# A change to a kernel

A Trainium2 kernel in raw Bass. Each change is traced through the code before it is run; then its result is given, and at the end why.

## The inputs

From the reference program:

~~~python
kernel_name = 'mk_adaln_d1_jaxref_r4_8fd093'
~~~

The reference program's inputs, by name, type and shape:

~~~text
L0_attn_x: float32 [4, 2048, 256]
L0_attn_Wq_down: float32 [256, 1024]
L0_attn_Wk_down: float32 [256, 1024]
L0_attn_Wv_down: float32 [256, 1024]
L0_attn_Wq_up_c: float32 [64, 8]
L0_attn_Wq_up_e: float32 [64, 8]
L0_attn_Wk_up_c: float32 [64, 8]
L0_attn_Wk_up_e: float32 [64, 8]
L0_attn_Wv_up: float32 [64, 16]
L0_attn_Wc: float32 [256, 256]
L0_ffn_gate_w: float32 [12, 256]
L0_ffn_expert_bias: float32 [12]
L0_ffn_w1: float32 [8, 512, 256]
L0_ffn_w2: float32 [8, 256, 512]
L0_c: float32 [4, 256]
L0_wmod: float32 [256, 1536]
~~~

## The kernel

This version passes the check below. Parts that the changes do not touch are left out, as marked.

~~~python
from contextlib import ExitStack
import numpy as np
import concourse.bass as bass
from concourse import mybir
ALU = mybir.AluOpType
ACT = mybir.ActivationFunctionType
F32 = mybir.dt.float32
BF16 = mybir.dt.bfloat16
I32 = mybir.dt.int32
U32 = mybir.dt.uint32
AX_X = mybir.AxisListType.X
P = 128
B, T, C = 4, 2048, 256
H, L, DH = 16, 64, 16
KC = C // P
NTOK = B * T
NT = NTOK // P
TT = T // P
BLK = 512
NB = NTOK // BLK
TPB = BLK // P
BPS = T // BLK
# ... lines 23 to 27 left out
QB = 256
NJ = T // QB
COMBOS = [(0, 0), (0, 1), (1, 0), (1, 1), (0, 2), (2, 0)]
SROWS = 16 * len(COMBOS)
MROWS = 3
E, EZ, F = 8, 4, 512
ET = E + EZ
FC = F // P
PARTS = [16, 24, 24]
FIRST = [sum(PARTS[:p]) for p in range(len(PARTS))]
NPARTS = len(PARTS)
NTH = NT // 2
SLOTS = [2 * n + E for n in PARTS]
HT = max(SLOTS) + 2
SCATTERING = 8
EARLY, AHEAD = 6, 3
NFILL = 12
ZR = [-(-(n + 2) // NFILL) for n in SLOTS]
NBP = 2
CE = C + 2 + 2 * NBP
TRASH = [FIRST[1] * P, FIRST[2] * P, 0]
BATCHES = [list(range(FIRST[p] // TT, (FIRST[p] + PARTS[p] - 1) // TT + 1)) for p in range(NPARTS)]
FLIGHT = 3
# ... lines 51 to 57 stand in the diff
class Steps:
    def __init__(self, eng, sem):
        self.eng, self.sem, self.base, self.n = eng, sem, 0, 0
    def at(self, base):
        self.base, self.n = base, 0
    def mark(self, ins):
        self.n += 1
        ins.then_inc(self.sem, 1)
    def wait(self):
        self.eng.wait_ge(self.sem, self.base + self.n)
    def link(self, ins):
        self.mark(ins)
        self.wait()
def wide(ap, dim, n):
    shape = list(ap.shape)
    shape[dim] = n
    return ap.broadcast_to(shape)
def staged(eng, *stages, peeled=0):
    def turn(b, j):
        for lag, stage in stages:
            at = (b, j - lag) if j >= lag else (b - 1, j - lag + BPS)
            if not isinstance(b, int) or 0 <= at[0] < B:
                stage(*at)
    for j in range(BPS):
        turn(0, j)
    with eng.Fori(1, B - peeled) as b:
        for j in range(BPS):
            turn(b, j)
    for b in range(B - peeled, B):
        for j in range(BPS):
# ... lines 88 to 90 left out
def build(nc, a, out):
    d, retired = {}, []
    with ExitStack() as ctx:
# ... lines 94 to 105 left out
        def sb(name, shape, dt=F32):
            return ctx.enter_context(nc.sbuf_tensor(name, shape, dt))
        ps = ctx.enter_context(nc.psum_tensor("ps", [P, 8, 512], F32))
        k = {
# ... lines 110 to 118 left out
            "bias": sb("bias", [P, ET]),
# ... lines 120 to 122 left out
        first = {n: [ctx.enter_context(nc.semaphore(f"f_{n}{j}")) for j in range(XB)] for n in "ox"}
        with ExitStack() as c2:
# ... lines 125 to 130 left out
            attention(nc, a, d, k, ps, g0, first, retired)
        with ExitStack() as c2:
# ... lines 133 to 136 left out
            r["tend"] = c2.enter_context(nc.sbuf_tensor("tend", [P, NPARTS, E], F32))
# ... lines 138 to 148 left out
            w = {"w2t": c2.enter_context(nc.sbuf_tensor("w2t", [P, E, FC, C], F32)),
                 "w1t": k["shared"][:, :, :].rearrange("p q n -> p (q n)").rearrange("p (e c f) -> p e c f", e=E, c=KC)}
            route(nc, a, d, k, r, w, w_in, w_ld, ps, out, scat, first, retired)
# ... lines 152 to 167 left out
def unit_products(pe, k, ps, ks, qs, u, at):
    i, c, h0, nh, w = UNITS[u]
    o, diag = unit_view(ps, u, at), c == i // 4
    for h in range(nh):
        first = w > 256 or h % (512 // w) == 0
        ins = pe.matmul(o[:, h, :], qs[0:SROWS, h0 + h, i * P:(i + 1) * P], ks[0:SROWS, h0 + h, 512 * c:512 * c + w],
                        start=first, stop=not diag, skip_group_check=w <= 256)
# ... lines 175 to 188 left out
def project(nc, a, d, k, ps, g0, retired):
    with ExitStack() as ctx:
        def sb(name, shape, dt=F32):
            return ctx.enter_context(nc.sbuf_tensor(name, shape, dt))
        def sem(name):
            retired.append(ctx.enter_context(nc.semaphore("p_" + name)))
            return retired[-1]
# ... lines 196 to 199 left out
        xin = sb("xin", [P, BPS, TPB, C])
        stats, mv = sb("stats", [P, TPB, 6]), sb("mv", [P, TPB, 2])
        std, rstd = sb("std", [P, TPB]), sb("rstd", [P, TPB])
        h_t = sb("h_t", [P, 2, KC, BLK])
        raw = sb("raw", [P, 2, 2, NM, BLK])
        rot, turned = sb("rot", [P, 2, BLK]), sb("turned", [P, 2, 2, BLK])
        parts = sb("parts", [P, 2, 3, 2, NM, BLK], BF16)
        vout = sb("vout", [P, 2, TPB, H, SLOT])
        tab_ld, norm_step, std_done, hn_done, tr_done, ht_done, ones_done = (
            sem(n) for n in ("tab", "norm", "std", "hn", "tr", "ht", "ones"))
        qk_done, v_done, copy_done, vcopy_done, rope_step, cos_done, hi_done, sub_done, mid_done, low_done = (
            sem(n) for n in ("qk", "v", "copy", "vcopy", "rope", "cos", "hi", "sub", "mid", "low"))
        x_ld = [sem(f"x{j}") for j in range(BPS)]
        st_parts = [sem(f"stp{j}") for j in range(2)]
        st_v = [sem(f"stv{j}") for j in range(2)]
        x_v = a["L0_attn_x"].rearrange("b (n j p) c -> b n p j c", p=P, j=TPB)
# ... lines 216 to 230 left out
        ld_c, ld_small, ld_mod, up_zero, ld_up, sig_done, pe_unit, evac, silu_done, row_step, row_st = (
            sem(f"s_{n}") for n in ("c", "small", "mod", "upz", "up", "sig", "pe", "evac", "silu", "row", "rst"))
        ld_down = [sem(f"s_down{x}") for x in range(3)]
        head_set = sem("head")
# ... lines 235 to 241 left out
        with nc.Block() as block:
            @block.sync
            def _(sp):
                def first_x(j):
                    sp.dma_start(xin[:, j, :, :], x_v[0, j]).then_inc(x_ld[j], 16)
# ... lines 247 to 256 left out
                for j in range(1, BPS):
                    first_x(j)
                sp.dma_start(mask_in[:, :], a["mask_qk"]).then_inc(ld_small, 16)
                bias = a["L0_ffn_expert_bias"].rearrange("(o e) -> o e", o=1)
                sp.dma_start(k["bias"][:, :], bias.broadcast_to([P, ET])).then_inc(ld_small, 16)
# ... lines 262 to 266 left out
                def store(b, j):
                    par, tok = j % 2, j * BLK
                    sp.wait_ge(vcopy_done, BPS * b + j + 2)
                    for n in range(TPB):
                        dst = d["v_ones"][bass.ds(b, 1), :, :, TPB * j + n, :]
                        sp.dma_start(dst.rearrange("o g p n -> (o p) g n"),
                                     vout[:, par, n, :, :].rearrange("p (g h) s -> p g (h s)", g=NG)).then_inc(st_v[par], 16)
                    sp.wait_ge(low_done, 2 * (BPS * b + j) + 2 + 4)
                    for x, name in enumerate(("q_parts", "k_parts")):
                        for m in range(NM):
                            for part in range(3):
                                dst = d[name][part, bass.ds(b, 1), :, HD * m:HD * (m + 1), tok:tok + BLK]
                                sp.dma_start(dst.rearrange("o h d t -> (o h) d t"),
                                             parts[:, par, part, x, m, :]).then_inc(st_parts[par], 16)
# ... lines 281 to 289 left out
                for t in range(NB):
                    if t == BPS + 1:
                        for par in range(2):
                            sp.wait_ge(st_parts[par], NPART * BPS // 2 + 1 + NPART * (1 - par))
                    m = t - BPS - 1
# ... lines 295 to 297 left out
                    store(t // BPS, t % BPS)
                for par in range(2):
                    sp.wait_ge(st_parts[par], NPART * NB // 2 + 1)
                    sp.wait_ge(st_v[par], NV * NB // 2 + 1)
# ... lines 302 to 304 left out
            def _(dve):
                def norm(b, j):
                    t = BPS * b + j
                    dve.wait_ge(x_ld[j], 16 * b + 16)
                    for n in range(TPB):
                        ins = dve.bn_stats(stats[:, n, :], xin[:, j, n, :])
                    ins.then_inc(norm_step, 1)
                    dve.wait_ge(norm_step, NORM * t + 1)
                    apart(dve)
                    for n in range(TPB):
                        ins = dve.bn_aggr(mv[:, n, :], stats[:, n, :])
                    ins.then_inc(norm_step, 1)
                def norm_end(b, j):
                    t = BPS * b + j
# ... lines 319 to 324 left out
                    ins.then_inc(hn_done, 1)
                def rotate(b, j):
                    t, par, tok = BPS * b + j, j % 2, j * BLK
# ... lines 328 to 331 left out
                    apart(dve)
                    dve.stream_shuffle(rot[:, :, :], raw[:, par, :, 1, :], [r ^ 1 for r in range(32)]).then_inc(rope_step, 1)
                    dve.wait_ge(rope_step, ROPE * t + 1 + 1)
                    dve.tensor_tensor(rot[:, :, :], rot[:, :, :], wide(sin[:, None, tok:tok + BLK], 1, 2),
# ... lines 336 to 338 left out
                    dve.tensor_tensor(raw[:, par, :, 1, :], turned[:, par, :, :], rot[:, :, :], ALU.add).then_inc(rope_step, 1)
                def split(b, j):
                    t, par = BPS * b + j, j % 2
                    for x in X:
                        dve.wait_ge(hi_done, 2 * t + x + 1)
                        dve.tensor_tensor(raw[:, par, x], raw[:, par, x], parts[:, par, 0, x], ALU.subtract).then_inc(sub_done, 1)
# ... lines 345 to 388 left out
                dve.tensor_scalar(k["ca1"][:, :, :], o[:, KC * B:2 * KC * B], 1.0, None, ALU.add).then_inc(evac, 1)
# ... lines 390 to 399 left out
            def _(pool):
# ... lines 401 to 404 left out
                apart(pool)
                s = Steps(pool, row_step)
                for p0, at in ((32, slice(0, C)), (64, slice(C, 2 * C))):
                    g, sg = rows[p0:p0 + B, at], sgn[p0:p0 + B, at]
                    s.link(pool.tensor_scalar(sg, g, 0.0, 2.0, ALU.is_ge, ALU.mult))
                    s.link(pool.tensor_scalar(sg, sg, -1.0, None, ALU.add))
# ... lines 411 to 413 left out
                s.link(pool.tensor_scalar(rows[64:64 + B, 0:C], rows[64:64 + B, 0:C], 1.0, None, ALU.add))
                pool.wait_ge(tab_ld, 64)
                def turn(b, j):
                    t, par, tok = BPS * b + j, j % 2, j * BLK
                    pool.wait_ge(copy_done, 2 * t + 2 + 2)
                    pool.tensor_tensor(turned[:, par, :, :], raw[:, par, :, 1, :], wide(cos[:, None, tok:tok + BLK], 1, 2),
                                       ALU.mult).then_inc(cos_done, 1)
                def low(b, j):
                    t, par = BPS * b + j, j % 2
                    for x in X:
                        pool.wait_ge(mid_done, 2 * t + x + 1)
                        pool.tensor_tensor(parts[:, par, 2, x], raw[:, par, x], parts[:, par, 1, x],
                                           ALU.subtract).then_inc(low_done, 1)
                staged(pool, (0, turn), (1, low))
                pool.wait_ge(low_done, 2 * NB + 4)
                pool.memset(g0["ks"][SROWS:SROWS + MROWS, :, :], 1.0)
            @block.scalar
            def _(act):
                def norm(b, j):
                    t = BPS * b + j
                    act.wait_ge(norm_step, NORM * t + 2)
                    act.activation(std[:, :], mv[:, :, 1], ACT.Sqrt, bias=k["eps"][:, :]).then_inc(std_done, 1)
                def modulate(b, j):
                    t = BPS * b + j
# ... lines 438 to 440 left out
                    if not isinstance(b, int) or b + 1 < B:
                        nxt = x_v[bass.ds(b + 1, 1), j].rearrange("o p j c -> (o p) j c")
                        act.dma_start(xin[:, j, :, :], nxt).then_inc(x_ld[j], 16)
                    act.wait_ge(v_done, t + 1)
                    apart(act)
                    for c in range(KC):
                        ins = act.activation(h_t[:, j % 2, c, :], hp[:, c, :], ACT.Identity, bias=k["mod"][:, c, bass.ds(b, 1)],
                                             scale=k["ca1"][:, c, bass.ds(b, 1)])
                    ins.then_inc(ht_done, 1)
                def copies(b, j):
                    t, par, n = BPS * b + j, j % 2, 2 * b + j // 2
                    for x in X:
                        act.wait_ge(qk_done, 2 * t + x + 1)
                        act.wait_ge(low_done, 2 * t + x + 1)
                        act.copy(raw[:, par, x], qk[:, NM * x:NM * (x + 1), :]).then_inc(copy_done, 1)
# ... lines 456 to 458 left out
                    act.wait_ge(st_v[par], NV * n + 1)
                    act.copy(vout[:, par, :, :, 0:DH], vp.rearrange("p n (j h s) -> p (n j) h s", h=H, s=DH)).then_inc(vcopy_done, 1)
                def split(b, j):
                    t, par, n = BPS * b + j, j % 2, 2 * b + j // 2
                    act.wait_ge(rope_step, ROPE * t + 3 + 1)
                    act.wait_ge(st_parts[par], NPART * n + 1)
                    for x in X:
                        act.copy(parts[:, par, 0, x], raw[:, par, x]).then_inc(hi_done, 1)
                    for x in X:
                        act.wait_ge(sub_done, 2 * t + x + 1)
                        act.copy(parts[:, par, 1, x], raw[:, par, x]).then_inc(mid_done, 1)
# ... lines 470 to 480 left out
            def _(pe):
                def transposes(b, j):
                    t = BPS * b + j
                    pe.wait_ge(hn_done, t + 1)
# ... lines 485 to 489 left out
                def products(b, j):
                    t, h = BPS * b + j, h_t[:, j % 2]
# ... lines 492 to 570 left out
                pe.wait_ge(copy_done, 2 * NB + 2)
                pe.wait_ge(vcopy_done, NB + 1)
# ... lines 573 to 708 left out
def attention(nc, a, d, k, ps, g0, first, retired):
    with ExitStack() as ctx:
        def sb(name, shape, dt=F32):
            return ctx.enter_context(nc.sbuf_tensor(name, shape, dt))
        def sem(name):
            retired.append(ctx.enter_context(nc.semaphore("a_" + name)))
            return retired[-1]
# ... lines 716 to 739 left out
        for n in range(NIT):
# ... lines 741 to 752 left out
            if n == NIT - 1:
                rest += [("blocks", t, i) for t in range(XB) for i in range(KC + 1)]
# ... lines 755 to 767 left out
        num, x_in = routed_inputs(k)
# ... lines 769 to 779 left out
        ld = [g0["ld"]] + [sem(f"ld{r}") for r in range(1, R)]
        v_ld = [sem(f"v{r}") for r in range(R)]
        red_ready, red_done = g0["red_ready"], g0["red_done"]
        m_ld, ones_ld, neg_done, part_step, mt_done = (sem(n) for n in ("mld", "ones", "neg", "part", "mt"))
        st_ready, exp_done, mask_done, pv_done, o_done, zero_set, zero_st = (
            sem(n) for n in ("str", "exp", "mask", "pv", "o", "zset", "zst"))
        o_st = [sem(f"ost{r}") for r in range(2)]
        den_ld, rec_done, rec_st = (sem(n) for n in ("den", "rec", "rst"))
        sc_ld, sc_done, sc_st = (sem(n) for n in ("scl", "scd", "scs"))
        wc_ld, wc_done, row_ld = (sem(n) for n in ("wc", "wcd", "row"))
# ... lines 790 to 798 left out
        with nc.Block() as block:
            @block.sync
            def _(sp):
# ... lines 802 to 818 left out
                def denominators(n):
# ... lines 820 to 832 left out
                def output(n, J, r):
                    sp.wait_ge(o_done, NJ * n + J + 1 + 2)
                    if J == 1 and n > 0:
                        denominators(n - 1)
# ... lines 837 to 848 left out
                    sp.wait_ge(rec_st, 16 * (n + 1))
                    if n > 0:
                        sp.wait_ge(sc_st, 32 * n)
                    for half in range(2):
                        at = slice(64 * half, 64 * half + 64)
                        inv = d["rden"][n // NG, None, HG * (n % NG):HG * (n % NG + 1), half * SC:(half + 1) * SC]
                        sp.dma_start(scaled[at, :], outputs(n, half)).then_inc(sc_ld, 16)
                        sp.dma_start(inverse[at, :], wide(inv, 0, DH)).then_inc(sc_ld, 16)
                def scaled_back(n):
                    sp.wait_ge(sc_done, 2 * (n + 1))
                    for half in range(2):
                        sp.dma_start(outputs(n, half), scaled[64 * half:64 * half + 64, :]).then_inc(sc_st, 16)
                def piece(b, tile, what, n, i):
                    sp.wait_ge(pv_done, NKT * b + tile + 1 + NPB)
                    if what == "ks":
                        load_keys(sp, d, n, i, ks[n % R], ld[n % R])
                    elif what == "qs":
                        load_queries(sp, d, n, i, qs[n % R], ld[n % R])
                    elif what == "v":
                        load_v(n, n % R, i)
                    elif what == "blocks":
                        if (n, i) == (0, 0):
                            sp.wait_ge(sc_st, 32 * NG)
# ... lines 872 to 878 stand in the diff
                        scaled_back(n)
                    elif what == "fill":
                        if (n, i) == (0, 0):
                            sp.wait_ge(zero_set, 2 + NPARTS)
                        fill(n, i)
                    elif i < KC:
                        rows = a["L0_attn_Wc"][i * P:(i + 1) * P, :].rearrange("(h d) n -> d h n", d=DH)
                        sp.dma_start(k["wc"][:, 0, i, :], rows).then_inc(wc_ld, 16)
                    else:
                        sp.dma_start(k["sbc"][:, :, 0, :], wide(d["ga_rows"][None, :, :], 0, P)).then_inc(wc_ld, 16)
                for i in range(NV):
                    load_v(0, 0, i)
                for what, n, x in course.sp_order:
                    if what == "out":
                        output(n, x, n % R)
                    elif what == "rows":
                        maxima(n, x, n % R)
                        if (n, x) == (0, 1):
                            for r in range(1, R):
                                sp.dma_start(ks[r][SROWS:SROWS + MROWS, :, :], ks[0][SROWS:SROWS + MROWS, :, :]).then_inc(ones_ld, 16)
                    else:
                        piece(n, *PIECES[n][x])
                for r in range(2):
# ... lines 902 to 907 left out
            def _(pool):
                def split(n, q):
                    t, neg, part = NJ * n + q, negm[:, q, :, :], mparts[:, q, :, :, :]
                    pool.wait_ge(neg_done, t + 1)
                    apart(pool)
# ... lines 913 to 916 left out
                    apart(pool)
# ... lines 918 to 921 left out
                def mask(n, b, m):
                    pool.wait_ge(exp_done, NSET * n + of_tile[m][-1] + 1 + NST)
                    apart(pool)
# ... lines 925 to 927 left out
                def weights():
                    pool.wait_ge(wc_ld, 16 * (KC + 1))
                    apart(pool)
# ... lines 931 to 938 left out
                def scale(n, i):
                    at = slice(i * QJ, (i + 1) * QJ)
                    pool.wait_ge(sc_ld, 64 * (n + 1))
                    apart(pool)
# ... lines 943 to 945 left out
                for what, n, x in course.pool_order:
# ... lines 947 to 951 left out
                    else:
                        if (n, x) == (1, DIAG[-KPJ]):
                            weights()
# ... lines 955 to 957 left out
            def _(pe):
# ... lines 959 to 965 left out
                def turn(n, q, at):
                    pe.wait_ge(part_step, PART * (NJ * n + q + 1))
                    pe.wait_ge(red_done, at - NRED + 1)
                    apart(pe)
# ... lines 970 to 1062 left out
def blocks(*stages):
    for s in range(NB + max(lag for lag, _ in stages)):
        for lag, stage in stages:
            if 0 <= s - lag < NB:
                stage(s - lag)
def chain_buffers(ctx, nc):
    n = max(PARTS)
    shapes = {"idxf": 2 * n, "oh": 2 * n * ET, "ohs": E * n, "flags": E * n, "cum": E * n, "rank": E * n, "cnt": E, "base": E,
              "posf": 2 * n, "slot": 2 * n, "wtmp": n}
    bufs = {name: ctx.enter_context(nc.sbuf_tensor("c_" + name, [P, w], F32)) for name, w in shapes.items()}
    bufs["cnt_i"] = ctx.enter_context(nc.sbuf_tensor("c_cnt_i", [P, E], I32))
    return bufs
class Chain:
    def __init__(self, ctx, nc, bufs, p):
# ... lines 1077 to 1085 left out
        self.ohs, self.flags, self.cum, self.rank = (view(x, E * n, "p (e t) -> p e t", e=E) for x in ("ohs", "flags", "cum", "rank"))
        self.cnt, self.cnt_i, self.base, self.wtmp = view("cnt", E), bufs["cnt_i"][:, :], view("base", E), view("wtmp", n)
        self.posf, self.slot = (view(x, 2 * n, "p (c t) -> p c t", c=2) for x in ("posf", "slot"))
    def chosen(self, dve, s, r):
# ... lines 1090 to 1096 left out
        s.link(dve.tensor_tensor(self.ohs[:, :, :].rearrange("p e n -> p n e"), self.oh[:, 0, :, 0:E], self.oh[:, 1, :, 0:E], ALU.add))
# ... lines 1098 to 1102 left out
    def extras(self, dve, s, r):
        t0, t1 = self.t0, self.t0 + self.n
        for lo in range(0, NT, NTH):
            a, b = max(lo, t0), min(lo + NTH, t1)
            if a < b:
                s.mark(dve.tensor_scalar(r["h2"][:, a:b, C], r["spare"][:, a:b], float(2 * P * lo - HT * P), 0.5, ALU.add, ALU.mult))
# ... lines 1109 to 1114 left out
    def zero_weights(self, dve, s, r):
        s.mark(dve.tensor_tensor(r["wz"][:, self.at], r["zero"][:, 0, self.at], r["w12"][:, self.at, 0], ALU.mult))
        s.link(dve.tensor_tensor(self.wtmp[:, :], r["zero"][:, 1, self.at], r["w12"][:, self.at, 1], ALU.mult))
        s.link(dve.tensor_tensor(r["wz"][:, self.at], r["wz"][:, self.at], self.wtmp[:, :], ALU.add))
    def counts(self, pe, r, bank):
        ohs, w = self.ohs[:, :, :].rearrange("p e t -> p (e t)"), self.n * E
        pe.matmul(bank[:, 0:w], r["tri"][:, :], ohs, start=True, stop=True)
        return pe.matmul(bank[:, 256:256 + w], r["ones"][:, :], ohs, start=True, stop=True)
    def ranks(self, dve, s, r, bank):
        p, n, w = self.p, self.n, self.n * E
        cum, rank, cnt, base, tend = self.cum, self.rank, self.cnt, self.base, r["tend"][:, self.p, :]
        flat = "p e t -> p (e t)"
        s.link(dve.tensor_tensor_scan(cum[:, :, :].rearrange(flat), self.flags[:, :, :].rearrange(flat), bank[:, 256:256 + w], 0.0, ALU.mult, ALU.add))
        s.mark(dve.tensor_scalar(self.cnt_i[:, :], cum[:, :, n - 1], float(P - 1), None, ALU.add))
        for c in range(2):
            s.mark(dve.tensor_reduce(r["zero"][:, c, self.at], self.oh[:, c, :, E:ET], AX_X, ALU.add))
        s.link(dve.tensor_tensor(rank[:, :, :].rearrange(flat), bank[:, 0:w], cum[:, :, :].rearrange(flat), ALU.add))
        s.mark(dve.tensor_scalar(self.cnt_i[:, :], self.cnt_i[:, :], 7, None, ALU.arith_shift_right))
        for c in range(2):
            s.mark(dve.scalar_tensor_tensor(self.slot[:, c, :], r["spare"][:, self.at], float(c), r["zero"][:, c, self.at], ALU.add, ALU.mult))
        s.wait()
        s.link(dve.tensor_copy(cnt[:, :], self.cnt_i[:, :]))
        s.link(dve.tensor_tensor_scan(tend, wide(r["ones"][:, 0:1], 1, E), cnt[:, :], 0.0, ALU.mult, ALU.add))
        s.link(dve.tensor_tensor(base[:, :], tend, cnt[:, :], ALU.subtract))
        s.link(dve.scalar_tensor_tensor(rank[:, :, :], wide(base[:, :, None], 2, n), float(P), rank[:, :, :], ALU.mult, ALU.add))
    def positions(self, dve, s, r, pos_done):
        n, rank = self.n, self.rank[:, :, :].rearrange("p e n -> p n e")
        for c in range(2):
            s.mark(dve.tensor_tensor(self.oh[:, c, :, 0:E], rank, self.oh[:, c, :, 0:E], ALU.mult))
        s.wait()
        for c in range(2):
            s.mark(dve.tensor_reduce(self.posf[:, c, :], self.oh[:, c, :, 0:E], AX_X, ALU.add))
        s.wait()
        for c in range(2):
            s.mark(dve.tensor_tensor(r["pos"][c][:, self.at], self.posf[:, c, :], self.slot[:, c, :], ALU.add))
        s.wait()
        dve.nop().then_inc(pos_done, 1)
def tile_table(dve, s, r, p, cmp, eidf, last, turned):
    tend, ht = r["tend"][:, p, :], SLOTS[p] + 2
    for j in range(2):
        s.mark(dve.tensor_scalar(last[:, j:j + 1], tend[:, E - 1:E], float(1 - j), None, ALU.add))
    s.link(dve.tensor_tensor(cmp[:, 0:ht, :], wide(tend[:, None, :], 1, ht), wide(r["iota_t"][:, 0:ht, None], 2, E), ALU.is_le))
    s.mark(dve.tensor_copy(r["npair"][:, p, :], last[:, :]))
    s.link(dve.tensor_reduce(eidf[:, 0:ht], cmp[:, 0:ht, :], AX_X, ALU.add))
# ... lines 1159 to 1161 left out
    s.link(dve.tensor_scalar(r["eidf"][:, p, 0:ht], eidf[:, 0:ht], float(E - 1), None, ALU.min))
    s.link(dve.tensor_copy(r["eid"][:, p, 0:ht], r["eidf"][:, p, 0:ht]))
def scatter_row(pool, d, r, t, c, scat):
    n, p = t - FIRST[part_of[t]], part_of[t]
    if c == 0 and n >= FLIGHT:
        pool.wait_ge(scat[n % FLIGHT], 32 * (n // FLIGHT))
    pool.indirect_dma_start(d[f"slot_x{p}"][:, :], bass.IndirectOffsetOnAxis(ap=r["pos"][c][:, t:t + 1], axis=0),
                            r["h2"][:, t, :], None).then_inc(scat[n % FLIGHT], 16)
def scatter_tile(pool, d, r, t, scat):
    for c in range(2):
        scatter_row(pool, d, r, t, c, scat)
def scattered(pool, p, scat):
    for q in range(FLIGHT):
        pool.wait_ge(scat[q], 32 * len(range(q, PARTS[p], FLIGHT)))
def load_weights(sp, a, w_in, w_ld, e, m):
    if m == 0:
        sp.dma_start(w_in[:, e % 2, 0, :].rearrange("p (f c) -> p f c", f=FC),
                     a["L0_ffn_w1"].rearrange("e (f p) c -> e p f c", p=P)[e]).then_inc(w_ld[0][e % 2], 16)
    else:
        sp.dma_start(w_in[:, e % 2, 1, :].rearrange("p (c f) -> p c f", c=KC),
                     a["L0_ffn_w2"].rearrange("e (c p) f -> e p c f", p=P)[e]).then_inc(w_ld[1][e % 2], 16)
def routed_inputs(k):
    return (k["shared"][:, 0, :].rearrange("p (x k b) -> p x k b", x=XB, k=KC),
            k["shared"][:, 1, :].rearrange("p (x j c) -> p x j c", x=XB, j=TPB))
def load_outputs(sp, d, num, t, c, o_ld):
# ... lines 1187 to 1194 stand in the diff
            return ctx.enter_context(nc.sbuf_tensor(name, shape, dt))
        def sem(name):
# ... lines 1197 to 1210 stand in the diff
            sem(n) for n in ("mult", "mod", "tr", "ht", "lg", "lgb", "top", "topi"))
        pc = [ps[:, 2 * j:2 * j + 2, :].rearrange("p n (j c) -> p (n j) c", j=2) for j in range(2)]
        pd = ps[:, 4:6, :].rearrange("p n (j c t) -> p (n j) c t", j=2, c=KC)
        pl = ps[:, 6, 0:TPB * ET].rearrange("p (j e) -> p j e", j=TPB)
        m_v = out.rearrange("b (n j p) c -> (b n) p j c", p=P, j=TPB)
        HK = H // KC
        bufs = chain_buffers(ctx, nc)
        chains = [Chain(ctx, nc, bufs, p) for p in range(NPARTS)]
        cmp, eidf = hn[:, :, :].rearrange("p j c -> p (j c)")[:, 0:HT * E].rearrange("p (t e) -> p t e", e=E), sb("eidf_all", [P, HT])
        last, turned = sb("last", [P, 2]), sb("turned_at", [P, HT])
        wt_done, wt_copy = sem("wtr"), sem("wtc")
        c_ld, cstep, oh_done, cnt_mm, pos_done, w_dif, w_sig = (sem(n) for n in ("c", "cstep", "oh", "cnt", "pos", "dif", "sig"))
        ext_zero = sem("ez")
        den, rec = sb("den_l", [P, HG * T // P]), sb("rec_l", [P, HG * T // P])
        den_ld, rec_done, rec_st = (sem(n) for n in ("den", "rec", "rst"))
        CONSTS = ["tri", "ones", "iota_e", "iota_t", "spare"]
        LASTS = [(FIRST[p] + PARTS[p]) // TPB - 1 for p in range(NPARTS)]
        bank = ps[:, 7, :]
        AT = NB + 1 - LASTS[1]
        with nc.Block() as block:
            @block.sync
            def _(sp):
# ... lines 1233 to 1254 stand in the diff
                        sp.dma_start(den[:, :], rows[:, DH, :, :]).then_inc(den_ld, 16)
                def inverses(t):
                    if t == 0:
                        sp.wait_ge(rec_done, 1)
                        rows = d["rden"][B - 1, H - HG:H, :].rearrange("h (c t) -> (h c) t", t=HG * T // P)
                        sp.dma_start(rows, rec[:, :]).then_inc(rec_st, 16)
                def tables(t):
                    if t == 0:
                        for n in CONSTS:
                            sp.dma_start(r[n][:, :], a[n]).then_inc(c_ld, 16)
                def weights(t):
                    if t == NB - 1:
                        for e in range(2):
                            for m in range(2):
                                load_weights(sp, a, w_in, w_ld, e, m)
# ... lines 1270 to 1282 stand in the diff
                    pe.wait_ge(o_ld[t % XB], 16 * KC * (t // XB + 1))
                    if t >= RAW:
                        pe.wait_ge(y_done, t - RAW + 1)
                    if t >= 2:
                        pe.wait_ge(mid_done, t - 1)
                    for n in range(TPB):
                        for c in range(KC):
                            ins = pe.matmul(pc[t % 2][:, n, :], num[:, t % XB, c, n * P:(n + 1) * P], k["wc"][:, t // BPS, c, :],
                                            start=(c == 0), stop=(c == KC - 1))
                    ins.then_inc(out_done, 1)
                def normed(t):
                    pe.wait_ge(mod_done, t + 1)
                    if t >= 1:
                        pe.wait_ge(ht_done, t)
                    for n in range(TPB):
                        for c in range(KC):
                            ins = pe.transpose(pd[:, n, c, :], r["h2"][:, TPB * t + n, c * P:(c + 1) * P], k["ident"][:, :])
                    ins.then_inc(tr_done, 1)
                def logits(t):
                    pe.wait_ge(ht_done, t + 1)
                    if t >= 1:
                        pe.wait_ge(lgb_done, t)
                    for n in range(TPB):
# ... lines 1306 to 1318 left out
                def weights(lo, hi):
                    def stage(t):
                        e = t - (NB - E)
                        if not lo <= e < hi:
                            return
                        for half in range(4):
# ... lines 1325 to 1327 left out
                            if n == 0:
                                pe.wait_ge(mid_done, NB)
                            if n >= 4:
                                pe.wait_ge(wt_copy, n - 3)
                            for q in range(4):
                                at = (q * KC + h) * P if m == 0 else ((q % 2) * FC + 2 * h + q // 2) * P
                                ins = pe.transpose(ps[:, half, q * P:(q + 1) * P], w_in[:, e % 2, m, at:at + P], k["ident"][:, :])
                            ins.then_inc(wt_done, 1)
                    return stage
                blocks((6, counts(0, 2)), (AT + 1, counts(1)), (0, output), (3, logits), (8, weights(0, 1)), (2, normed), (8, weights(1, E)))
            @block.vector
            def _(dve):
                def attended(t):
                    if t >= RAW:
                        at = num[:, t % XB, KC - 1, :]
                        dve.wait_ge(o_ld[t % XB], 16 * KC * (t // XB + 1))
                        dve.wait_ge(i_ld, 16 * (t - RAW + 1))
                        dve.tensor_tensor(at, at, rbc[:, :], ALU.mult).then_inc(y_done, 1)
                def inverses(t):
                    if t == 0:
                        dve.wait_ge(den_ld, 16)
                        dve.reciprocal(rec[:, :], den[:, :]).then_inc(rec_done, 1)
                def shifted(t):
                    dve.wait_ge(mult_done, t + 1)
# ... lines 1352 to 1367 stand in the diff
                        ins = dve.bn_aggr(mv[:, n, :], stats[:, n, :])
                    ins.then_inc(aggr_done, 1)
                def scales(t):
                    dve.wait_ge(std_done, t + 1)
                    dve.reciprocal(rstd[:, :], std[:, :]).then_inc(rstd_done, 1)
                    dve.wait_ge(rstd_done, t + 1)
                    dve.scalar_tensor_tensor(nmr[:, :], mv[:, :, 0], -1.0, rstd[:, :], ALU.mult, ALU.mult).then_inc(nmr_done, 1)
                def top2(t):
                    at = r["top"][:, TPB * t:TPB * (t + 1), :]
                    dve.wait_ge(lg_done, t + 1)
                    if t >= 1:
                        dve.wait_ge(topi_done, t)
                    dve.tensor_tensor(lg[:, :, :], pl, wide(k["bias"][:, None, :], 1, TPB), ALU.add).then_inc(lgb_done, 1)
                    dve.wait_ge(lgb_done, t + 1)
                    for n in range(TPB):
                        ins = dve.max(at[:, n, :], lg[:, n, :])
                    ins.then_inc(top_done, 1)
                    dve.wait_ge(top_done, t + 1)
                    for n in range(TPB):
                        ins = dve.max_index(r["topi"][:, TPB * t + n, :], at[:, n, :], lg[:, n, :])
                    ins.then_inc(topi_done, 1)
                s = Steps(dve, cstep)
                def table(t):
# ... lines 1391 to 1415 left out
                    return stage
                def zeros(t):
                    if t == LASTS[0]:
                        chains[0].zero_weights(dve, s, r)
                def tables(p):
                    def stage(t):
                        if t == LASTS[p + 1]:
                            dve.wait_ge(mult_done, NB)
                            tile_table(dve, s, r, p, cmp, eidf, last, turned)
                    return stage
                dve.memset(r["h2"][:, :, C:CE], 0.0).then_inc(ext_zero, 1)
                dve.wait_ge(ext_zero, 1)
                blocks((2, scales), (3, shifted), (5, top2), (0, attended), (1, residual), (4, inverses), (4, table),
                       (5, chosen(0, 2)), (5, tables(1)), (6, placed(0, 2)), (7, zeros), (AT, chosen(1)),
                       (AT, tables(0)), (AT + 2, placed(1)))
                tile_table(dve, s, r, NPARTS - 1, cmp, eidf, last, turned)
            @block.scalar
            def _(act):
                def deviation(t):
                    act.wait_ge(aggr_done, t + 1)
                    act.activation(std[:, :], mv[:, :, 1], ACT.Sqrt, bias=k["eps"][:, :]).then_inc(std_done, 1)
                def normalise(t):
                    act.wait_ge(nmr_done, t + 1)
# ... lines 1439 to 1445 stand in the diff
                    act.wait_ge(tr_done, t + 1)
                    if t >= 1:
                        act.wait_ge(lg_done, t)
                    act.copy(h2_t[:, :, :, :], pd).then_inc(ht_done, 1)
                def shares(*parts):
                    def stage(t):
                        for p in parts:
                            if t == LASTS[p]:
                                act.wait_ge(w_dif, p + 1)
                                chains[p].shares(act, r, w_sig)
                    return stage
                def weights(t):
# ... lines 1458 to 1463 stand in the diff
                        dst = w["w1t"][:, e, h, :] if m == 0 else w["w2t"][:, e, 2 * h:2 * h + 2, :].rearrange("p f c -> p (f c)")
                        act.copy(dst, ps[:, half, :]).then_inc(wt_copy, 1)
                blocks((1, deviation), (1, normalise), (5, shares(0, 2)), (AT + 1, shares(1)), (2, normed), (8, weights))
            @block.gpsimd
            def _(pool):
                def modulate(t):
                    pool.wait_ge(hn_done, t + 1)
                    if t >= 1:
                        pool.wait_ge(mod_done, t)
                    apart(pool)
                    pool.tensor_tensor(h2s[:, :, :], hn[:, :, :], wide(k["sbc"][:, t // BPS, 1, None, :], 1, TPB), ALU.mult).then_inc(mult_done, 1)
                todo = [(t, c) for t in range(PARTS[0]) for c in range(2)]
                def scatter():
                    t, c = todo.pop(0)
                    scatter_row(pool, d, r, t, c, scat[0])
                def scatters(t):
                    if t >= NB - SCATTERING:
                        pool.wait_ge(pos_done, 2)
                        pool.wait_ge(mult_done, t + 1)
                        for _ in range(2):
                            scatter()
                blocks((0, modulate), (0, scatters))
# ... lines 1486 to 1489 left out
                for n in range(2 * AHEAD):
                    pool.wait_ge(wt_done, 4 * E - 2 * (2 * AHEAD - 1 - n))
# ... lines 1492 to 1499 left out
        ins = dve.scalar_tensor_tensor(zb[:, q, j, :], r["h2"][:, t, 0:C], r["wz"][:, t:t + 1], k["gb"][:, t // TT, :],
                                       ALU.mult, ALU.mult)
    ins.then_inc(done, 1)
def add_zero_terms(pool, zb, ov, n, group, done, st):
    pool.wait_ge(done, n + 1)
    apart(pool)
    pool.dma_start(ov[group], zb[:, n % 2, :, :], accum_op=ALU.add).then_inc(st[n % 2], 16)
def experts(nc, d, k, r, w, zb, ps, out, scat):
    with ExitStack() as ctx:
        def sb(name, shape, dt=F32):
            return ctx.enter_context(nc.sbuf_tensor(name, shape, dt))
        def sem(name):
            return ctx.enter_context(nc.semaphore(f"e_{name}"))
        def per_part(name):
            return [sem(f"{name}{p}") for p in range(NPARTS)]
        YR = 4
        NPAIR = [n // 2 for n in SLOTS]
        xs, ys, gm = sb("xs", [P, 2, 2, CE]), sb("ys", [P, YR, C]), sb("gm", [P, YR, C])
# ... lines 1518 to 1521 left out
        x_ld = [[sem(f"x{p}{j}") for j in range(2)] for p in range(NPARTS)]
        add_done = [[sem(f"add{p}{j}") for j in range(2)] for p in range(NPARTS)]
        tx_done, xt_done, w1_done, up_done, silu_done, down_done, y_done, meta_done, step = (
            per_part(n) for n in ("tx", "xt", "w1", "up", "silu", "down", "y", "meta", "step"))
        scat = scat + [[sem(f"scat{p}{q}") for q in range(FLIGHT)] for p in range(len(scat), NPARTS)]
        x_ready, added, z_done = sem("xr"), sem("added"), sem("z")
        z_st = [sem(f"zst{q}") for q in range(2)]
        px, ph, py = ps[:, 0, :], ps[:, 1:3, :], ps[:, 3:5, :]
# ... lines 1530 to 1556 left out
        with nc.Block() as block:
            @block.sync
            def _(sp):
# ... lines 1560 to 1562 left out
                for p in range(NPARTS):
                    def load(t, q):
                        sp.dma_start(xs[:, p % 2, q, :], xv[p][bass.ds(t, 1)].rearrange("o p c -> (o p) c")).then_inc(x_ld[p][q], 16)
                    def body(t, q, i):
                        sp.wait_ge(tx_done[p], t + 1)
                        sp.wait_ge(meta_done[p], t + 1)
                        load(t + 2, q)
# ... lines 1570 to 1574 left out
                    load(0, 0)
                    load(1, 1)
# ... lines 1577 to 1579 left out
            def _(pe):
                used = []
                for p in range(NPARTS):
                    def turn_x(t, q, i):
                        pe.wait_ge(x_ld[p][q], 16 * i + 16)
                        if not isinstance(t, int) or t > 0:
                            pe.wait_ge(xt_done[p], t)
                        for c in range(KC):
                            ins = pe.transpose(px[:, c * P:(c + 1) * P], xs[:, p % 2, q, c * P:(c + 1) * P], k["ident"][:, :])
# ... lines 1589 to 1597 left out
                    def down(t, q):
                        e = pe.value_load(r["eid"][0:1, p, bass.ds(t, 1)], min_val=0, max_val=E - 1)
# ... lines 1600 to 1616 left out
                    if p > 0:
                        pe.wait_ge(y_done[p - 1], used[p - 1][0] + used[p - 1][1] + 2)
                        apart(pe)
# ... lines 1620 to 1622 left out
            def _(act):
                used = []
                for p in range(NPARTS):
# ... lines 1626 to 1631 left out
                    def copy_w1(t, q):
                        e = act.value_load(r["eid"][0:1, p, bass.ds(t, 1)], min_val=0, max_val=E - 1)
# ... lines 1634 to 1638 left out
                    if p > 0:
                        act.wait_ge(w1_done[p - 1], used[p - 1][0] + used[p - 1][1] + 2)
                        apart(act)
# ... lines 1642 to 1645 left out
                    if p > 0:
                        with act.If(used[p - 1][0] > 0):
                            act.wait_ge(down_done[p - 1], used[p - 1][0] + used[p - 1][1])
                            apart(act)
# ... lines 1650 to 1653 left out
            def _(dve):
                for p in range(NPARTS):
# ... lines 1656 to 1658 left out
                    def meta(t):
                        q, g = t % 2, t % YR
                        x = xs[:, p % 2, q, :]
                        dve.wait_ge(x_ld[p][q], 16 * (t // 2 + 1))
# ... lines 1663 to 1669 left out
                        s.link(dve.scalar_tensor_tensor(share[:, q, 0:nb], x[:, C + 2 + NBP:C + 2 + NBP + nb], hit[:, q, 1:2],
                                                        part[:, q, 0:nb], ALU.mult, ALU.add))
                        dve.nop().then_inc(meta_done[p], 1)
                        s.link(dve.tensor_scalar(gm[:, g, :], k["gb"][:, batches[0], :], share[:, q, 0:1], None, ALU.mult))
                        for j in range(1, nb):
                            s.link(dve.scalar_tensor_tensor(gm[:, g, :], k["gb"][:, batches[j], :], share[:, q, j:j + 1], gm[:, g, :],
                                                            ALU.mult, ALU.add))
# ... lines 1677 to 1697 left out
            def _(pool):
                for p in range(NPARTS):
                    def body(t, q, i):
# ... lines 1701 to 1709 left out
                        apart(pool)
                        pool.indirect_dma_start(rows, bass.IndirectOffsetOnAxis(ap=idx[:, p, t:t + 1], axis=0), ys[:, t % YR, :], None,
                                                compute_op=ALU.add).then_inc(add_done[p][q], 16)
# ... lines 1713 to 1734 left out
                    for q in range(2):
                        with pool.If(used[q] > 0):
                            pool.wait_ge(add_done[p][q], 16 * used[q])
                            apart(pool)
# ... lines 1739 to 1741 left out
_INS = ["L0_attn_x", "L0_attn_Wq_down", "L0_attn_Wk_down", "L0_attn_Wv_down", "L0_attn_Wq_up_c", "L0_attn_Wq_up_e",
# ... lines 1743 to 1777 left out
~~~

## The check

Each version is built for the chip and then run in the instruction-level simulator with its race detector on. The run must end, and the outputs must be finite and agree with the reference within bounds. A version can fail by a data race, a semaphore race, a deadlock, NaN or inf, wrong values, a read of memory that it has not written, or a refusal by the build. The simulator fills memory that was never written with NaN and refuses most reads of bytes that still belong to an earlier tile.

## Change 1, to the kernel above

~~~diff
--- before.py
+++ after.py
@@ -51,7 +51,7 @@
 GROUPS_OF = [list(range(FIRST[p] // TPB, (FIRST[p] + PARTS[p]) // TPB)) for p in range(NPARTS)]
 ZTERMS = [GROUPS_OF[2][:2], GROUPS_OF[2][2:], GROUPS_OF[0] + GROUPS_OF[1]]
 part_of = [p for p, n in enumerate(PARTS) for _ in range(n)]
-XB = 4
+XB, XR = 4, 6
 BIG = 1e30
 def apart(eng):
     eng.nop(nofuse=True)
@@ -872,7 +872,7 @@
                         if i < KC:
                             load_outputs(sp, d, num, n, i, first["o"])
                         else:
-                            load_rows(sp, a, x_in, n, first["x"])
+                            load_rows(sp, a, x_in[:, n, :, :], n, first["x"][n])
                     elif what == "in":
                         unscaled(n)
                     elif what == "back":
@@ -1187,8 +1187,8 @@
     b, tok = t // BPS, t % BPS * BLK
     rows = d["attn_t"][b, 2 * c:2 * c + 2, :, tok:tok + BLK].rearrange("g (h s) t -> s (g h) t", s=SLOT)
     sp.dma_start(num[:, t % XB, c, :], rows[0:DH]).then_inc(o_ld[t % XB], 16)
-def load_rows(sp, a, x_in, t, x_ld):
-    sp.dma_start(x_in[:, t % XB, :, :], a["L0_attn_x"].rearrange("b (n j p) c -> (b n) p j c", p=P, j=TPB)[t]).then_inc(x_ld[t % XB], 16)
+def load_rows(sp, a, x, t, x_ld):
+    sp.dma_start(x, a["L0_attn_x"].rearrange("b (n j p) c -> (b n) p j c", p=P, j=TPB)[t]).then_inc(x_ld, 16)
 def route(nc, a, d, k, r, w, w_in, w_ld, ps, out, scat, first, retired):
     with ExitStack() as ctx:
         def sb(name, shape, dt=F32):
@@ -1197,14 +1197,15 @@
             return ctx.enter_context(nc.semaphore("r_" + name))
         RAW = NB - BPS
         num, x_in = routed_inputs(k)
-        rbc, x_mid = sb("rbc", [P, BLK]), sb("x_midb", [P, 2, TPB, C])
+        rbc, x_more = sb("rbc", [P, BLK]), sb("x_more", [P, XR - XB, TPB, C])
+        x_mid = [x_in[:, j, :, :] for j in range(XB)] + [x_more[:, j, :, :] for j in range(XR - XB)]
         stats, mv = sb("stats2", [P, TPB, 6]), sb("mv2", [P, TPB, 2])
         std, rstd, nmr = sb("std2", [P, TPB]), sb("rstd2", [P, TPB]), sb("nmr2", [P, TPB])
         hn, h2s, h2_t = sb("hn", [P, TPB, C]), sb("h2s", [P, TPB, C]), sb("h2_t", [P, TPB, KC, P])
         lg = sb("lg", [P, TPB, ET])
         i_ld = sem("i")
-        o_ld, x_ld = first["o"], first["x"]
-        x_st = [sem(f"xs{j}") for j in range(2)]
+        o_ld, x_ld = first["o"], first["x"] + [sem(f"x{j}") for j in range(XB, XR)]
+        x_st = [sem(f"xs{j}") for j in range(XR)]
         y_done, out_done, mid_done, stat_done, aggr_done, std_done, rstd_done, nmr_done, hn_done = (
             sem(n) for n in ("y", "out", "mid", "stat", "aggr", "std", "rstd", "nmr", "hn"))
         mult_done, mod_done, tr_done, ht_done, lg_done, lgb_done, top_done, topi_done = (
@@ -1233,22 +1234,25 @@
                 def load(t):
                     if t < XB:
                         return
-                    b, tok = t // BPS, t % BPS * BLK
                     sp.wait_ge(out_done, t - XB + 1)
                     for c in range(KC):
                         load_outputs(sp, d, num, t, c, o_ld)
+                    if t >= XR:
+                        sp.wait_ge(x_st[t % XR], 16 * (t // XR))
+                        sp.wait_ge(hn_done, t - XR + 1)
+                    load_rows(sp, a, x_mid[t % XR], t, x_ld[t % XR])
+                def divisors(t):
                     if t >= RAW:
+                        b, tok = t // BPS, t % BPS * BLK
                         if t == RAW:
                             sp.wait_ge(rec_st, 16)
                         if t > RAW:
                             sp.wait_ge(y_done, t - RAW)
                         inv = d["rden"][b, None, HK:2 * HK, tok:tok + BLK]
                         sp.dma_start(rbc[:, :], wide(inv, 0, DH)).then_inc(i_ld, 16)
-                    sp.wait_ge(mid_done, t - XB + 1)
-                    load_rows(sp, a, x_in, t, x_ld)
                 def store(t):
                     sp.wait_ge(mid_done, t + 1)
-                    sp.dma_start(m_v[t], x_mid[:, t % 2, :, :]).then_inc(x_st[t % 2], 16)
+                    sp.dma_start(m_v[t], x_mid[t % XR]).then_inc(x_st[t % XR], 16)
                 def denominators(t):
                     if t == 0:
                         rows = d["attn_t"][B - 1, NG - 1].rearrange("(h s) (c t) -> h s c t", s=SLOT, t=HG * T // P)
@@ -1270,13 +1274,13 @@
                 def clear(t):
                     for done in retired[t::NB]:
                         sp.sem_clear(done)
-                blocks((0, load), (0, denominators), (0, tables), (6, inverses), (3, store), (1, weights), (4, clear))
+                blocks((0, load), (0, denominators), (0, tables), (6, inverses), (3, store), (0, divisors), (1, weights), (4, clear))
                 for e in range(2, E):
                     for m in range(2):
                         sp.wait_ge(wt_done, 4 * (e - 2) + 2 * (m + 1))
                         load_weights(sp, a, w_in, w_ld, e, m)
-                for par in range(2):
-                    sp.wait_ge(x_st[par], 16 * NB // 2)
+                for j in range(XR):
+                    sp.wait_ge(x_st[j], 16 * len(range(j, NB, XR)))
             @block.tensor
             def _(pe):
                 def output(t):
@@ -1352,16 +1356,13 @@
                     dve.tensor_tensor(r["h2"][:, TPB * t:TPB * (t + 1), 0:C], h2s[:, :, :],
                                       wide(k["sbc"][:, t // BPS, 0, None, :], 1, TPB), ALU.add).then_inc(mod_done, 1)
                 def residual(t):
-                    par = t % 2
+                    x = x_mid[t % XR]
                     dve.wait_ge(out_done, t + 1)
-                    dve.wait_ge(x_ld[t % XB], 16 * (t // XB + 1))
-                    if t >= 2:
-                        dve.wait_ge(x_st[par], 16 * (t // 2))
-                        dve.wait_ge(hn_done, t - 1)
-                    dve.tensor_tensor(x_mid[:, par, :, :], pc[par], x_in[:, t % XB, :, :], ALU.add).then_inc(mid_done, 1)
+                    dve.wait_ge(x_ld[t % XR], 16 * (t // XR + 1))
+                    dve.tensor_tensor(x, pc[t % 2], x, ALU.add).then_inc(mid_done, 1)
                     dve.wait_ge(mid_done, t + 1)
                     for n in range(TPB):
-                        ins = dve.bn_stats(stats[:, n, :], x_mid[:, par, n, :])
+                        ins = dve.bn_stats(stats[:, n, :], x[:, n, :])
                     ins.then_inc(stat_done, 1)
                     dve.wait_ge(stat_done, t + 1)
                     for n in range(TPB):
@@ -1439,7 +1440,7 @@
                     if t >= 1:
                         act.wait_ge(mult_done, t)
                     for n in range(TPB):
-                        ins = act.activation(hn[:, n, :], x_mid[:, t % 2, n, :], ACT.Identity, bias=nmr[:, n:n + 1],
+                        ins = act.activation(hn[:, n, :], x_mid[t % XR][:, n, :], ACT.Identity, bias=nmr[:, n:n + 1],
                                              scale=rstd[:, n:n + 1])
                     ins.then_inc(hn_done, 1)
                 def normed(t):
@@ -1458,6 +1459,10 @@
                     e = t - (NB - E)
                     if e < 0:
                         return
+                    if e == E // 2:
+                        for j in range(XB):
+                            act.wait_ge(x_st[j], 16 * len(range(j, NB, XR)))
+                        apart(act)
                     for half in range(4):
                         m, h = half // 2, half % 2
                         act.wait_ge(wt_done, 4 * e + half + 1)
~~~

### Trace

1. The hunks, in order.
- Constants: `XB, XR = 4, 6`.
- Attention's `blocks` pieces pass `x_in[:, n, :, :]` and `first["x"][n]` explicitly.
- `load_rows` takes its destination and one semaphore.
- Route storage: `x_midb` [P,2,TPB,C] becomes `x_more` [P,2,TPB,C]. `x_mid` is a list of six slots, 0-3 in `x_in` and 4-5 in `x_more`. `x_ld` grows from 4 to 6 semaphores and `x_st` from 2 to 6.
- SP: `load` changes its waits, `divisors` is split out after `store`, and the store and final waits are indexed by slot.
- DVE `residual` adds in place and drops its `x_st` and `hn_done` waits.
- ACT `normalise` reads the slot. ACT `weights` waits on `x_st[0..3]` at e = 4.

2. Space and shapes. XR - XB = 2, so `x_more` has exactly the bytes of `x_midb`, at the same place in the allocation order. Each slot is [P,4,256], the shape of `pc[t % 2]` (4 x 256 fp32 over two banks). `dve.tensor_tensor(x, pc[t % 2], x, ALU.add)` has one PSUM input and one SBUF input with an fp32 SBUF output. The Trainium skill's PSUM page allows VectorE one PSUM tensor input, so the operands are legal. Input and output are the same bytes element by element, and `tensor_tensor` has no mode that streams two halves. Closed.

3. Semaphore budget. Route gains 2 (`x4`, `x5`) and 4 (`xs2` to `xs5`), so 6 in all. The names `r_x4` and `r_xs2` collide with no printed name. The full live count includes left-out lines, so no total can be formed. Printed route semaphores come to about 40 with the new ones, and the skill's figure is 256 per core. No fault is shown.

4. Who fills each slot before its first read? Slots 0-3 are filled in attention with `first["x"][n]` for n = 0..3, 16 each. `load(4)` and `load(5)` write slots 4 and 5 with `x_ld[4]` and `x_ld[5]`. `residual(t)` waits `x_ld[t % XR] >= 16 * (t // XR + 1)`. For t = 0 that is slot 0 at 16, for t = 4 slot 4 at 16, for t = 6 slot 0 at 32, and for t = 15 slot 3 at 48. Slot 3 is loaded for t = 3, 9, 15, which gives 48. The counts agree.

5. Slot reuse. `load(6)` waits `x_st[0] >= 16`, which is store(0), and `hn_done >= 1`, which is normalise(0). `load(12)` waits `x_st[0] >= 32` (stores 0 and 6) and `hn_done >= 7` (normalise(6)). `load(15)` waits `x_st[3] >= 32` and `hn_done >= 10` (normalise(9)). The other reader is `bn_stats`. It is followed by `stat_done`, `aggr_done`, `std_done`, `nmr_done` and then `hn_done`, so it is covered. The DVE in-place write precedes the store through `mid_done`. Each reload therefore comes after every access to the old block. At most one load and one store per slot semaphore are in flight, because `load(t)` waits for store(t-6), and store(t) follows `mid_done`, which needs load(t).

6. Removed waits in `residual`: did `hn_done >= t - 1` protect anything else?
- `mv` and `stats`: at DVE step s = t + 1, `scales(t-1)` runs before `residual(t)` and waits `std_done >= t`. ACT has then read `mv`, and the earlier `bn_aggr` has read `stats`.
- `mv[:, :, 0]` is also read by DVE's own `scalar_tensor_tensor` in that `scales`. ACT `normalise` does not read `mv`.
- `nmr` and `rstd`: `scales(t)` overwrites them while normalise(t-1) must be over. The old wait covered only normalise(t-2). What covers t-1 is `std_done >= t + 1`: deviation(t) is issued after normalise(t-1) on ACT, whose queue the skill's TensorE page calls strict FIFO. That path is untouched.

7. `pc` reuse: PE `output(t)` still waits `mid_done >= t - 1`, which covers residual(t-2) on the same parity. `num` reuse: `load(t)` keeps `out_done >= t - XB + 1`. The former `mid_done` wait in `load` served only `x_in` and is replaced by step 5.

8. Can SP's new order deadlock? At step s SP runs load(s), inverses(s-6), store(s-3), divisors(s).
- s = 6: load(6) needs out_done 3, store(0) issued at s = 3, and hn_done 1. normalise(0) needs only block 0.
- s = 12: load(12) needs out_done 9 and hn_done 7. store(9) needs mid_done 10, which DVE reaches at its step 10, before attended(12). divisors(12) needs rec_st, issued at SP step 6. Then attended(12) gets i_ld 16.
- s = 13: store(10) needs mid_done 11, which is residual(10) at DVE step 11. That lies before attended(12) in DVE order. divisors(13) needs y_done 1.
- s = 15: store(12) needs mid_done 13, which is residual(12) at DVE step 13, behind attended(13). attended(13) needs i_ld 32, given at SP step 13. divisors(15) needs y_done 3, which is attended(14), fed at step 14.

No store placed ahead of `divisors(t)` depends on attended(t). No cycle is found.

9. `rbc` is a single buffer. divisors(t) waits y_done t-12, so the previous reader is over. `i_ld` has one transfer in flight.

10. The w1t overlay. `w1t` spans 8192 floats at 1024 per expert. Experts 0-3 cover `shared[:, 0]` (`num`) and experts 4-7 cover `shared[:, 1]`, the four `x_in` slots. Before, `mid_done` sufficed; now slots 0-3 are also read by stores and by `normalise`. Is e = 4 soon enough? e = 4 is t = 12, ACT step 20, and its `x_st[j]` waits come before its copies. The counts are 3 each: j = 0 {0,6,12}, j = 1 {1,7,13}, j = 2 {2,8,14}, j = 3 {3,9,15}, so 48. ACT's normalise(15) ran at step 16, and normed(15) at step 17 waited `tr_done` 16, which follows `mod_done`, `mult_done` and `hn_done` 16. `bn_stats` of block 15 finished before `std_done` 16. Closed by the new waits.

11. Can that ACT wait block its own supply? store(15) is at SP step 18 and needs only mid_done 16. It comes before SP's loop of `wt_done` waits. The weights for e = 0, 1 are issued at step 16 with no wait. So `x_st` completes without ACT step 20.

12. Experts 0-3 over `num`: PE waits `mid_done >= NB` before the first transpose, so all of `output` and `attended` is over. Unchanged.

13. Slots 4-5 lie in the route context's own allocation. Their first writer is now a DMA at SP step 4, inside route's Block. Attention's closing lines are partly left out, but the same bytes were already written by DVE from block 0. `out` stores all have a final wait: 3,3,3,3,2,2 sum to 16. Experts' accumulates into `out` thus start after every store.

14. Weighing: slot counts, reuse waits, the split of `divisors` and the final waits all agree. The riskiest new access is ACT's `act.copy` into `w1t[4]` over slots still being stored, and `act.wait_ge(x_st[j], 16 * len(range(j, NB, XR)))` closes it. The remaining doubt is the semaphore count with six more, whose total cannot be formed. The forecast is that the version passes.

Verdict before the run: it passes the check (chance of passing: 88 in 100).

### Result

The version passed the check. It also gave the right result on a Trainium2 chip.

## Why change 1 passed

A near version failed with a semaphore race:

~~~text
SemaphoreRace: SP (I-26210) waits for semaphore $192 r_xs0 >= 16, which can be met by SP (I-26183) (incremented it to 16) and also by SP (I-26200) (incremented it to 32): on hardware the wait may pass after either.
~~~

From that version to this one:

~~~diff
--- before.py
+++ after.py
@@ -1206,5 +1206,5 @@
         i_ld = sem("i")
         o_ld, x_ld = first["o"], first["x"] + [sem(f"x{j}") for j in range(XB, XR)]
-        x_st = [sem(f"xs{j}") for j in range(2)]
+        x_st = [sem(f"xs{j}") for j in range(XR)]
         y_done, out_done, mid_done, stat_done, aggr_done, std_done, rstd_done, nmr_done, hn_done = (
             sem(n) for n in ("y", "out", "mid", "stat", "aggr", "std", "rstd", "nmr", "hn"))
@@ -1239,5 +1239,5 @@
                         load_outputs(sp, d, num, t, c, o_ld)
                     if t >= XR:
-                        sp.wait_ge(x_st[t % 2], 16 * ((t - XR) // 2 + 1))
+                        sp.wait_ge(x_st[t % XR], 16 * (t // XR))
                         sp.wait_ge(hn_done, t - XR + 1)
                     load_rows(sp, a, x_mid[t % XR], t, x_ld[t % XR])
@@ -1253,5 +1253,5 @@
                 def store(t):
                     sp.wait_ge(mid_done, t + 1)
-                    sp.dma_start(m_v[t], x_mid[t % XR]).then_inc(x_st[t % 2], 16)
+                    sp.dma_start(m_v[t], x_mid[t % XR]).then_inc(x_st[t % XR], 16)
                 def denominators(t):
                     if t == 0:
@@ -1280,6 +1280,6 @@
                         sp.wait_ge(wt_done, 4 * (e - 2) + 2 * (m + 1))
                         load_weights(sp, a, w_in, w_ld, e, m)
-                for par in range(2):
-                    sp.wait_ge(x_st[par], 16 * NB // 2)
+                for j in range(XR):
+                    sp.wait_ge(x_st[j], 16 * len(range(j, NB, XR)))
             @block.tensor
             def _(pe):
@@ -1461,6 +1461,6 @@
                         return
                     if e == E // 2:
-                        for par in range(2):
-                            act.wait_ge(x_st[par], 16 * NB // 2)
+                        for j in range(XB):
+                            act.wait_ge(x_st[j], 16 * len(range(j, NB, XR)))
                         apart(act)
                     for half in range(4):
~~~

The riskiest place is reloading a slot. `load(6)` sends a DMA into slot 0, from which `store(0)` may still be reading. It is held by `sp.wait_ge(x_st[t % XR], 16 * (t // XR))`, here `x_st[0] >= 16`, and by `hn_done >= 1`. With one semaphore per slot, the only store issued on `x_st[0]` by then is `store(0)`. `store(6)` needs `mid_done >= 7`, so it follows `load(6)`, which itself passed that wait.

The near version indexed by `t % 2`. SP issues `store(0)`, `store(1)` and `store(2)` in steps 3, 4 and 5, before `load(6)`. `store(0)` and `store(2)` both increment `r_xs0`, to 16 and 32, and nothing makes the second wait for the first. The message shows this pattern: a wait for 16, met by the increment to 16 or the one to 32. That these are stores 0 and 2 follows from the code.

Before the change, two semaphores sufficed because `residual` waited `x_st[par] >= 16 * (t // 2)` before `mid_done`, so stores of one parity never overlapped. The change removes that wait.

The deciding rule is in the message and in the Trainium skill's DMA page: with two DMAs in flight on one semaphore, early increments of the later one can fill the count.

The trace in hindsight. The forecast was right. Step 5 decided it: `load(6)`, `load(12)` and `load(15)` have the right counts, and at most one store per slot semaphore is in flight. The near version fails at exactly that property. Step 10 adds the `w1t` overlay, whose waits of 48 on slots 0 to 3 recount correctly. Step 3 rested on left-out lines for the semaphore total; the result settles that doubt, since the version builds and runs. Step 13 rested partly on left-out closing lines of attention; the simulator and chip runs raised nothing there.

To carry over. When a ring of buffers grows and a wait that kept the DMAs on each semaphore apart is removed, count how many DMAs on one semaphore can be in flight at each wait. Here one store semaphore per slot keeps that at one.
